# A change to a kernel

A Trainium2 kernel in Tile for eight cores. Each change is traced through the code before it is run; then its result is given, and at the end why.

## The inputs

From the reference program:

~~~python
kernel_name = 'mk_seq_postln_d1_jaxref_r8_7f1e28'
_drawn_inputs = setup_float32
def setup_float32(seed: int=0):
    np.random.seed(seed)
    _w = jnp.asarray
    def _L0_attn_setup():
        import jax, jax.numpy as jnp
        import numpy as np
        HIDDEN = 256
        N_HEADS = 16
        HEAD_DIM = HIDDEN // N_HEADS
        def rotate_half(x):
            x1, x2 = jnp.split(x, 2, axis=-1)
            return jnp.concatenate([-x2, x1], axis=-1)
        key = jax.random.key(0)
        k0, k1, k2, k3, k4 = jax.random.split(key, 5)
        B, S = (1, 256)
        scale = 1.0 / np.sqrt(HIDDEN)
        return {'hidden_states': jax.random.normal(k0, (B, S, HIDDEN), dtype=jnp.float32), 'Wq': jax.random.normal(k1, (HIDDEN, HIDDEN), dtype=jnp.float32) * scale, 'Wk': jax.random.normal(k2, (HIDDEN, HIDDEN), dtype=jnp.float32) * scale, 'Wv': jax.random.normal(k3, (HIDDEN, HIDDEN), dtype=jnp.float32) * scale, 'Wo': jax.random.normal(k4, (HIDDEN, HIDDEN), dtype=jnp.float32) * scale, 'gate': jnp.zeros((1, N_HEADS, 1, 1), dtype=jnp.float32)}
    _L0_attn_in = _L0_attn_setup()
    def _L0_ffn_setup():
        import jax, jax.numpy as jnp
        import numpy as np
        B, S, H = (2, 128, 256)
        E, K, F = (8, 2, 176)
        N_SHARED = 2
        FS = F * N_SHARED
        ROUTED_SCALE = 1.0
        def _swiglu_mlp(x, wg, wu, wd):
            return jax.nn.silu(x @ wg.T) * (x @ wu.T) @ wd.T
        key = jax.random.key(0)
        ks = jax.random.split(key, 8)
        def w(k, shape, fan_in):
            return jax.random.normal(k, shape, jnp.float32) * (1.0 / np.sqrt(fan_in))
        return {'hidden_states': jax.random.normal(ks[0], (B, S, H), jnp.float32), 'gate_weight': w(ks[1], (E, H), H), 'w_gate': w(ks[2], (E, F, H), H), 'w_up': w(ks[3], (E, F, H), H), 'w_down': w(ks[4], (E, H, F), F), 'sw_gate': w(ks[5], (FS, H), H), 'sw_up': w(ks[6], (FS, H), H), 'sw_down': w(ks[7], (H, FS), FS)}
    _L0_ffn_in = _L0_ffn_setup()
    _d = {'L0_attn_hidden_states': _L0_attn_in['hidden_states'], 'L0_attn_Wq': _L0_attn_in['Wq'], 'L0_attn_Wk': _L0_attn_in['Wk'], 'L0_attn_Wv': _L0_attn_in['Wv'], 'L0_attn_Wo': _L0_attn_in['Wo'], 'L0_attn_gate': _L0_attn_in['gate'], 'L0_ffn_gate_weight': _L0_ffn_in['gate_weight'], 'L0_ffn_w_gate': _L0_ffn_in['w_gate'], 'L0_ffn_w_up': _L0_ffn_in['w_up'], 'L0_ffn_w_down': _L0_ffn_in['w_down'], 'L0_ffn_sw_gate': _L0_ffn_in['sw_gate'], 'L0_ffn_sw_up': _L0_ffn_in['sw_up'], 'L0_ffn_sw_down': _L0_ffn_in['sw_down']}
    _x0 = _d['L0_attn_hidden_states']
    _d['L0_attn_hidden_states'] = jax.random.normal(jax.random.fold_in(jax.random.key(0), 1), (4, 512, 256), dtype=_x0.dtype)
    del _x0
    return _d
def setup_float32(seed=0):
    import zlib
    import numpy as np
    out = dict(_drawn_inputs(seed))
    spreads = {'L0_attn_gate': (0.0, 0.742)}
    factors = {}
    for name, (base, spread) in spreads.items():
        noise = np.random.default_rng([zlib.crc32(name.encode()), seed]).standard_normal(out[name].shape)
        drawn = base * np.exp(spread * noise) if base else spread * noise
        out[name] = jnp.asarray(drawn.astype(out[name].dtype))
    for name, factor in factors.items():
        out[name] = (out[name] * factor).astype(out[name].dtype)
    return out
def setup_inputs():
    return {k: jnp.asarray(v).astype(jnp.bfloat16) for k, v in setup_float32(0).items()}
~~~

## The kernel

This version passes the check below.

~~~python
import numpy as np
import ml_dtypes
from concourse import bass, mybir
from concourse.libnrt import PhysicalAddress
from concourse.replica_groups import get_dma_mask_from_physical, logical_to_physical_core_id
BF = mybir.dt.bfloat16
F32 = mybir.dt.float32
AF = mybir.ActivationFunctionType
OP = mybir.AluOpType
ET = mybir.EngineType
NH, HD, H = 16, 16, 256
E, F, FS = 8, 176, 352
NT = 14
LIM = 70.0
def input_shard_spec():
    return {"L0_attn_hidden_states": (("core_a", "core_b"), None, None)}
def _bf(a):
    return np.ascontiguousarray(np.asarray(a, np.float32).astype(ml_dtypes.bfloat16))
def _constants():
    inv = 1.0 / 10000.0 ** (np.arange(0, H, 2, dtype=np.float32) / np.float32(H))
    fr = np.arange(512, dtype=np.float32)[None, :] * inv[:, None]
    cos, sin = np.cos(fr), np.sin(fr)
    rope = np.stack([cos, sin], 1)
    rope = np.concatenate([rope, rope[:, :, :256]], 2)
    sel = np.zeros((16, 11, 128), np.float32)
    for j in range(11):
        for p in range(128):
            sel[(128 * j + p) // F, j, p] = 1.0
    return _bf(rope), _bf(sel.reshape(16, -1))
def kernel(tc, ins, outs):
    nc = tc.nc
    x = ins["L0_attn_hidden_states"]
    out = outs[0]
    rope_np, sel_np = _constants()
    rope_d = nc.inline_tensor(rope_np, name="rope_tab")
    sel_d = nc.inline_tensor(sel_np, name="sel_tab")
    PE, ACT, DVE = ET.PE, ET.Activation, ET.DVE
    U32 = mybir.dt.uint32
    with (
        tc.sbuf_pool(name="sb", bufs=1) as sb,
        tc.sbuf_pool(name="wk", bufs=2) as wk,
        tc.psum_pool(name="ps", bufs=2) as ps,
    ):
        def big(name, shape, dt=F32):
            return ps.tile(shape, dt, name=name, tag="s", bufs=2)
        def side_bank(name, shape, dt=F32):
            return ps.tile(shape, dt, name=name, tag="c", bufs=2)
        def acc_bank(name, shape, dt=F32):
            return ps.tile(shape, dt, name=name, tag="pv", bufs=1)
        def y_bank(name, shape, dt=F32):
            return ps.tile(shape, dt, name=name, tag="y", bufs=1)
        T = {}
        for name, shape in (
            ("xT", [128, 2, 512]), ("xo", [128, 2, H]), ("rope", [128, 2, 512]), ("ident", [128, 128]),
            ("hmask", [128, 8, 128]), ("warm", [128, 256]), ("hm", [128, 8]), ("gt", [128, NH]), ("gwn", [8, H]),
            ("sel", [128, 11 * 128]), ("swdn", [128, 2, 384]), ("wdn", [128, 2, E, F]),
            ("va", [128, 4, NH, HD + 2]), ("cwp", [128, 2, 128]),
            ("wTg", [128, 2, E * F]), ("wTu", [128, 2, E * F]), ("wTsg", [128, 2, 384]), ("wTsu", [128, 2, 384]),
            ("nWq", [128, 2, H]), ("nWk", [128, 2, H]), ("nWv", [128, 2, H]), ("nWo", [128, 2, H]),
            ("tWq", [128, 2, H]), ("tWk", [128, 2, H]), ("tWv", [128, 2, H]),
            ("q_r", [128, 2, 256]), ("k_r", [128, 2, 512]), ("kf", [128, 2, 512]), ("qf", [128, 2, 256]),
            ("mblk", [128, 2, 144]), ("woT", [128, 2, H]), ("gwT", [128, 2, 8]), ("wdT", [128, NT, H]),
            ("kft", [128, 4, 2, 128]), ("t1", [128, 2, NH, HD]), ("x1", [128, 2, H]), ("yo", [128, 2, H]),
            ("x1T", [128, 2, 2, 128]), ("cwT", [128, 2, 128]), ("recv", [128, 2, 8, H]),
        ):
            T[name] = sb.tile(shape, BF, name=name)
        xT, xo, rope, ident, hmask, warm, hm = (T[k] for k in ("xT", "xo", "rope", "ident", "hmask", "warm", "hm"))
        q_r, k_r, va, kf, qf, mblk = (T[k] for k in ("q_r", "k_r", "va", "kf", "qf", "mblk"))
        woT, gwT, wdT, t1, x1, yo, x1T, cwT, recv, sel, cwp = (
            T[k] for k in ("woT", "gwT", "wdT", "t1", "x1", "yo", "x1T", "cwT", "recv", "sel", "cwp")
        )
        scr = sb.tile([128, 1], F32, name="scr")
        cst = sb.tile([128, 8], F32, name="cst")
        gg = sb.tile([128, 2, NH], F32, name="gg")
        ggr = sb.tile([128, NH], F32, name="ggr")
        def halves(a):
            return a.rearrange("(q p) c -> p q c", p=128)
        wd_flat = T["wdn"][:].rearrange("p c e f -> p c (e f)")
        pvs = {}
        V = {}
        qh = {}
        raws = {}
        def start():
            nc.vector.memset(warm[:].bitcast(U32), 0)
            nc.vector.memset(hm[:], 1.0)
            nc.vector.memset(ident[:], 1.0)
            nc.scalar.dma_start(out=T["nWq"][:], in_=halves(ins["L0_attn_Wq"]))
            nc.scalar.dma_start(out=T["nWk"][:], in_=halves(ins["L0_attn_Wk"]))
            nc.scalar.activation(scr[:], warm[:, 0:1], AF.Exp)
            nc.gpsimd.affine_select(
                out=ident[:], in_=ident[:], pattern=[[-1, 128]], base=0, channel_multiplier=1,
                compare_op=OP.is_equal, fill=0.0,
            )
            nc.gpsimd.affine_select(
                out=hm[:], in_=hm[:], pattern=[[-HD, 8]], base=0, channel_multiplier=1, compare_op=OP.is_ge, fill=0.0
            )
            nc.gpsimd.affine_select(
                out=hm[:], in_=hm[:], pattern=[[HD, 8]], base=HD - 1, channel_multiplier=-1, compare_op=OP.is_ge, fill=0.0
            )
            for arm in tc.SwitchCoreId([ET.SP], n=128):
                o = (arm.logical % 2) * 256
                nc.sync.dma_start_transpose(out=xT[:, :, 0:256], in_=x[0, o : o + 256, :])
                nc.sync.dma_start(out=rope[:], in_=rope_d[:, :, o : o + 512])
                nc.sync.dma_start_transpose(out=xT[:, :, 256:512], in_=x[0, 256 - o : 512 - o, :])
                nc.sync.dma_start(out=xo[:], in_=halves(x[0, o : o + 256, :]))
            nc.gpsimd.dma_start(out=T["nWv"][:], in_=halves(ins["L0_attn_Wv"]))
            nc.gpsimd.dma_start(
                out=T["gt"][:], in_=ins["L0_attn_gate"].rearrange("a h b c -> (a b c) h").to_broadcast([128, NH])
            )
            nc.gpsimd.dma_start(out=T["gwn"][:], in_=ins["L0_ffn_gate_weight"][:, :])
            nc.gpsimd.dma_start(out=T["nWo"][:], in_=halves(ins["L0_attn_Wo"]))
            nc.vector.memset(sel[:].bitcast(U32), 0)
            nc.vector.memset(T["swdn"][:, :, FS:], 0.0)
            for k in ("wTsg", "wTsu"):
                nc.vector.memset(T[k][:, :, FS:], 0.0)
            nc.vector.memset(va[:, :, :, HD + 1 : HD + 2], 1.0)
            nc.vector.memset(cst[:, 0:1], -0.5)
            nc.vector.memset(cst[:, 1:2], 1e-5)
            nc.vector.memset(cwp[:], 0.0)
            nc.vector.tensor_copy(hmask[:], hm[:].unsqueeze(2).to_broadcast([128, 8, 128]))
            nc.gpsimd.dma_start(out=sel[0:16, :], in_=sel_d[:, :])
            nc.gpsimd.dma_start(out=T["swdn"][:, :, 0:FS], in_=halves(ins["L0_ffn_sw_down"]))
            for hc in range(2):
                nc.sync.dma_start(
                    out=T["wdn"][:, hc],
                    in_=ins["L0_ffn_w_down"][:, hc * 128 : (hc + 1) * 128, :].rearrange("e p f -> p e f"),
                )
            nc.sync.dma_start_transpose(out=T["wTg"][:], in_=ins["L0_ffn_w_gate"].rearrange("e f h -> (e f) h"))
            nc.sync.dma_start_transpose(out=T["wTu"][:], in_=ins["L0_ffn_w_up"].rearrange("e f h -> (e f) h"))
            nc.sync.dma_start_transpose(out=T["wTsg"][:, :, 0:FS], in_=ins["L0_ffn_sw_gate"][:, :])
            nc.sync.dma_start_transpose(out=T["wTsu"][:, :, 0:FS], in_=ins["L0_ffn_sw_up"][:, :])
            for hc in range(2):
                nc.sync.dma_start_transpose(out=wdT[:, 0:11, hc * 128 : (hc + 1) * 128], in_=wd_flat[:, hc, :])
                nc.sync.dma_start_transpose(out=wdT[:, 11:14, hc * 128 : (hc + 1) * 128], in_=T["swdn"][:, hc, :])
            pwm = y_bank("pwm", [128, 256])
            for _ in range(10):
                nc.tensor.matmul(pwm[:], lhsT=warm[:, 0:128], rhs=warm[:], start=True, stop=True)
        def wtrans(k, eng, alloc):
            p = alloc("pw", [128, 2, H], BF)
            for oc in range(2):
                for hc in range(2):
                    nc.tensor.transpose(
                        p[:, hc, oc * 128 : (oc + 1) * 128], T["n" + k][:, oc, hc * 128 : (hc + 1) * 128], ident[:]
                    )
            eng(T["t" + k][:], p[:])
        def proj(wname, tok0, alloc):
            p = alloc("pq", [128, 2, 256])
            for dc in range(2):
                for hc in range(2):
                    nc.tensor.matmul(
                        p[:, dc, :], lhsT=T["t" + wname][:, hc, dc * 128 : (dc + 1) * 128],
                        rhs=xT[:, hc, tok0 : tok0 + 256], start=(hc == 0), stop=(hc == 1),
                    )
            raws[wname, tok0] = p
        def copy_raw(wname, tok0):
            raw = sb.tile([128, 2, 256], BF, name="raw%s%d" % (wname, tok0))
            nc.scalar.copy(raw[:], raws[wname, tok0][:])
            return raw
        def rot(raw, tok0, dst, dst0, dc, eng=nc.vector):
            a = wk.tile([128, 256], BF, name="ra")
            b = wk.tile([128, 256], BF, name="rb")
            eng.tensor_tensor(out=a[:], in0=raw[:, dc, :], in1=rope[:, 0, tok0 : tok0 + 256], op=OP.mult)
            eng.tensor_tensor(out=b[:], in0=raw[:, 1 - dc, :], in1=rope[:, 1, tok0 : tok0 + 256], op=OP.mult)
            eng.tensor_tensor(
                out=dst[:, dc, dst0 : dst0 + 256], in0=a[:], in1=b[:], op=OP.add if dc else OP.subtract
            )
        def mask_q(qt, dc, h0=0, h1=8, eng=nc.vector):
            if (qt, dc) not in qh:
                qh[qt, dc] = sb.tile([128, 8, 128], BF, name="qh%d%d" % (qt, dc))
            eng.tensor_tensor(
                out=qh[qt, dc][:, h0:h1, :],
                in0=q_r[:, dc, qt * 128 : (qt + 1) * 128].unsqueeze(1).to_broadcast([128, h1 - h0, 128]),
                in1=hmask[:, h0:h1, :], op=OP.mult,
            )
        def values(t2, alloc, eng):
            p = alloc("pv_", [128, 2, H])
            for i in range(2):
                tt = t2 * 2 + i
                for hc in range(2):
                    nc.tensor.matmul(
                        p[:, i, :], lhsT=xT[:, hc, tt * 128 : (tt + 1) * 128], rhs=T["tWv"][:, hc, :],
                        start=(hc == 0), stop=(hc == 1),
                    )
            eng(va[:, t2 * 2 : t2 * 2 + 2, :, 0:HD], p[:].rearrange("p t (h d) -> p t h d", h=NH))
        sc, ex_ = {}, {}
        def scores(u):
            qt, j = divmod(u, 8)
            dc, h0 = j // 4, 2 * (j % 4)
            s = big("s", [128, 4, 2, 128])
            for kt in range(4):
                nc.tensor.matmul(
                    s[:, kt], lhsT=k_r[:, dc, kt * 128 : (kt + 1) * 128], rhs=qh[qt, dc][:, h0 : h0 + 2, :],
                    start=True, stop=True,
                )
            sc[u] = s
        def exps(u):
            e = wk.tile([128, 4, 2, 128], BF, name="e", bufs=4)
            nc.scalar.activation(e[:], sc.pop(u)[:], AF.Exp, scale=0.25)
            ex_[u] = e
        def pv_unit(u):
            qt, j = divmod(u, 8)
            e = ex_.pop(u)
            if qt not in pvs:
                pvs[qt] = (y_bank if qt else acc_bank)("pv%d" % qt, [128, NH, HD + 1])
            for hh in range(2):
                h = 2 * j + hh
                for kt in range(4):
                    nc.tensor.matmul(
                        pvs[qt][:, h, :], lhsT=e[:, kt, hh, :], rhs=va[:, kt, h, 0 : HD + 1], start=(kt == 0), stop=(kt == 3)
                    )
        def check_sq():
            V["sq"] = {}
            for src, n in ((q_r, 256), (k_r, 512)):
                V["sq"][n] = sb.tile([128, 2, n], BF, name="sq%d" % n)
                nc.gpsimd.tensor_tensor(out=V["sq"][n][:], in0=src[:], in1=src[:], op=OP.mult)
        def check_norm():
            pn = y_bank("pn", [128, 6, 2, 8])
            for n, t0, nt in ((256, 0, 2), (512, 2, 4)):
                for t in range(nt):
                    for dc in range(2):
                        nc.tensor.matmul(
                            pn[:, t0 + t, dc, :], lhsT=V["sq"][n][:, dc, t * 128 : (t + 1) * 128], rhs=hm[:],
                            start=True, stop=True,
                        )
            V["nmax"] = sb.tile([128, 2], BF, name="nmax")
            for i, a in enumerate((pn[:, 0:2], pn[:, 2:6])):
                nc.vector.tensor_reduce(
                    V["nmax"][:, i : i + 1], a.rearrange("p t c h -> p (t c h)"), axis=mybir.AxisListType.X, op=OP.max
                )
        def check_flag():
            pf = y_bank("pf", [1, 2, 128])
            for i in range(2):
                nc.tensor.matmul(pf[:, i, :], lhsT=V["nmax"][:, i : i + 1], rhs=ident[:], start=True, stop=True)
            top = sb.tile([1, 2], F32, name="ntop")
            flag = sb.tile([1, 1], mybir.dt.int32, name="flag")
            nc.vector.tensor_reduce(top[:], pf[:], axis=mybir.AxisListType.X, op=OP.max)
            nc.vector.tensor_scalar(
                out=flag[:], in0=top[:, 0:1], scalar1=top[:, 1:2], scalar2=16.0 * LIM * LIM, op0=OP.mult, op1=OP.is_gt
            )
            V["flag"] = flag
        def read_flag():
            V["reg"] = nc.values_load(V["flag"][:], engines=(PE, ACT, DVE), min_val=0, max_val=1)
        def exact_softmax(qt):
            with tc.If(V["reg"] != 0):
                mx = wk.tile([128, NH], BF, name="fmx")
                for h in range(NH):
                    s = side_bank("fs", [128, 512])
                    nc.tensor.matmul(
                        s[:], lhsT=qh[qt, h // 8][:, h % 8, :], rhs=k_r[:, h // 8, :], start=True, stop=True
                    )
                    nc.vector.tensor_reduce(mx[:, h : h + 1], s[:], axis=mybir.AxisListType.X, op=OP.max)
                pm = side_bank("fpm", [NH, 128], BF)
                nc.tensor.transpose(pm[:], mx[:], ident[:])
                neg = wk.tile([NH, 128], BF, name="fneg")
                nc.vector.memset(neg[:], -1.0)
                mb = wk.tile([NH, NH, 128], BF, name="fmb")
                nc.vector.tensor_tensor(
                    out=mb[:], in0=pm[:].unsqueeze(1).to_broadcast([NH, NH, 128]),
                    in1=ident[0:NH, 0:NH].unsqueeze(2).to_broadcast([NH, NH, 128]), op=OP.mult,
                )
                for h0 in range(0, NH, 4):
                    dc, hh = h0 // 8, h0 % 8
                    po = side_bank("fpo", [4 * (HD + 2), 512])
                    for kt in range(4):
                        s = side_bank("fs", [128, 512])
                        nc.tensor.matmul(
                            s[:], lhsT=k_r[:, dc, kt * 128 : (kt + 1) * 128], rhs=qh[qt, dc][:, hh : hh + 4, :],
                            start=True, stop=False,
                        )
                        nc.tensor.matmul(s[:], lhsT=neg[:], rhs=mb[:, h0 : h0 + 4, :], start=False, stop=True)
                        e = wk.tile([128, 512], BF, name="fe")
                        nc.scalar.activation(e[:], s[:], AF.Exp, scale=0.25)
                        nc.tensor.matmul(
                            po[:], lhsT=va[:, kt, h0 : h0 + 4, :].rearrange("p h e -> p (h e)"), rhs=e[:],
                            start=(kt == 0), stop=(kt == 3),
                        )
                    oT = wk.tile([4 * (HD + 2), 4, 128], BF, name="foT")
                    nc.vector.tensor_copy(oT[:].rearrange("p h t -> p (h t)"), po[:])
                    pt = side_bank("fpt", [128, 4, 90], BF)
                    ptf = pt[:].rearrange("p h e -> p (h e)")
                    for h in range(4):
                        nc.tensor.transpose(ptf[:, h * 72 : (h + 1) * 72], oT[:, h, :], ident[0:72, 0:72])
                    ra = wk.tile([128, 4], F32, name="fra")
                    nc.vector.reciprocal(ra[:], pt[:, :, HD])
                    nc.vector.tensor_tensor(
                        out=V["t2", qt][:, h0 : h0 + 4, :], in0=pt[:, :, 0:HD],
                        in1=ra[:].unsqueeze(2).to_broadcast([128, 4, HD]), op=OP.mult,
                    )
        fx = {}
        def half(t, dc):
            return t[:] if dc is None else t[:, dc, :]
        def feats_exp(src, dc=None):
            key = src is k_r, dc
            fx[key] = sb.tile([128, 512] if src is k_r else [128, 2, 256], BF, name="fx%d%d" % (key[0], dc or 0))
            nc.scalar.activation(fx[key][:], half(src, dc), AF.Exp)
        def feats(src, dst, dc=None):
            key = src is k_r, dc
            r = wk.tile([128, 512] if src is k_r else [128, 2, 256], BF, name="rl%d" % key[0], bufs=1)
            nc.vector.tensor_scalar(out=r[:], in0=half(src, dc), scalar1=0.0, scalar2=None, op0=OP.max)
            nc.vector.tensor_scalar(out=fx[key][:], in0=fx[key][:], scalar1=1.0, scalar2=None, op0=OP.min)
            nc.vector.tensor_tensor(out=half(dst, dc), in0=fx[key][:], in1=r[:], op=OP.add)
        def memory_t(dc):
            pt = side_bank("pkf", [128, 4, 128], BF)
            for t in range(4):
                nc.tensor.transpose(pt[:, t, :], kf[:, dc, t * 128 : (t + 1) * 128], ident[:])
            nc.vector.tensor_copy(T["kft"][:, :, dc, :], pt[:])
        def memory(dc):
            pm = side_bank("pm", [128, 144])
            for tt in range(4):
                nc.tensor.matmul(
                    pm[:], lhsT=T["kft"][:, tt, dc, :],
                    rhs=va[:, tt, dc * 8 : dc * 8 + 8, :].rearrange("p h e -> p (h e)"),
                    start=(tt == 0), stop=(tt == 3),
                )
            nc.vector.tensor_tensor(
                out=mblk[:, dc, :].rearrange("p (h e) -> p h e", h=8), in0=pm[:].rearrange("p (h e) -> p h e", h=8),
                in1=hmask[:, :, 0 : HD + 2], op=OP.mult,
            )
        def gates_exp():
            nc.scalar.activation(gg[:, 0, :], T["gt"][:], AF.Exp, scale=-1.0)
            nc.scalar.activation(gg[:, 1, :], T["gt"][:], AF.Exp, scale=1.0)
        def gates():
            nc.vector.tensor_scalar(
                out=va[:, :, :, HD], in0=gg[:, 1, :].unsqueeze(1).to_broadcast([128, 4, NH]), scalar1=1.0, scalar2=1e30,
                op0=OP.add, op1=OP.min,
            )
            nc.vector.tensor_scalar(out=gg[:, 0, :], in0=gg[:, 0, :], scalar1=1.0, scalar2=None, op0=OP.add)
            nc.vector.reciprocal(ggr[:], gg[:, 0, :])
        def prep_wo():
            p = y_bank("pwo", [128, 2, H + 8], BF)
            for oc in range(2):
                for hc in range(2):
                    nc.tensor.transpose(
                        p[:, hc, oc * 128 : (oc + 1) * 128], T["nWo"][:, oc, hc * 128 : (hc + 1) * 128], ident[:]
                    )
            for hc in range(2):
                nc.tensor.transpose(p[:, hc, H : H + 8], T["gwn"][:, hc * 128 : (hc + 1) * 128], ident[0:8, 0:8])
            V["pwo"] = p
        def copy_wo():
            nc.vector.tensor_copy(woT[:], V["pwo"][:, :, 0:H])
            nc.vector.tensor_copy(gwT[:], V["pwo"][:, :, H : H + 8])
        def lin(qt):
            pm = side_bank("pmo", [128, NH, HD + 2])
            for dc in range(2):
                nc.tensor.matmul(
                    pm[:, dc * 8 : dc * 8 + 8, :].rearrange("p h e -> p (h e)"),
                    lhsT=qf[:, dc, qt * 128 : (qt + 1) * 128], rhs=mblk[:, dc, :], start=True, stop=True,
                )
            ra = wk.tile([128, NH], F32, name="ra0")
            nc.vector.reciprocal(ra[:], pm[:, :, HD + 1])
            nc.vector.tensor_tensor(out=ra[:], in0=ra[:], in1=ggr[:], op=OP.mult)
            nc.vector.tensor_tensor(
                out=t1[:, qt], in0=pm[:, :, 0:HD], in1=ra[:].unsqueeze(2).to_broadcast([128, NH, HD]), op=OP.mult
            )
        def attn_a(qt, h0=0, h1=NH):
            pv = pvs[qt]
            if ("t2", qt) not in V:
                V["t2", qt] = wk.tile([128, NH, HD], BF, name="t2")
            ra = wk.tile([128, NH], F32, name="ra1", bufs=3)
            nc.vector.reciprocal(ra[:, h0:h1], pv[:, h0:h1, HD])
            nc.vector.tensor_tensor(
                out=V["t2", qt][:, h0:h1, :], in0=pv[:, h0:h1, 0:HD],
                in1=ra[:, h0:h1].unsqueeze(2).to_broadcast([128, h1 - h0, HD]), op=OP.mult,
            )
        def attn_s(qt):
            V["pct", qt] = acc_bank("pct", [128, 2, 128])
            for dc in range(2):
                nc.tensor.matmul(
                    V["pct", qt][:, dc, :], lhsT=t1[:, qt, dc * 8 : dc * 8 + 8, :], rhs=ident[:],
                    start=(dc == 0), stop=False,
                )
        def attn_b(qt):
            cT = wk.tile([128, 2, 128], BF, name="cT")
            for dc in range(2):
                nc.tensor.matmul(
                    V["pct", qt][:, dc, :], lhsT=V["t2", qt][:, dc * 8 : dc * 8 + 8, :], rhs=ident[:],
                    start=False, stop=(dc == 1),
                )
            nc.vector.tensor_copy(cT[:], V["pct", qt][:])
            V["cT", qt] = cT
        def ln_a(key, r):
            st = wk.tile([128, 6], F32, name="st")
            mv = wk.tile([128, 2], F32, name="mv")
            nc.vector.bn_stats(st[:], r)
            nc.vector.bn_aggr(mv[:], st[:])
            rs = wk.tile([128, 1], F32, name="rs")
            nc.gpsimd.tensor_tensor(out=rs[:], in0=mv[:, 1:2], in1=cst[:, 1:2], op=OP.add)
            nc.gpsimd.tensor_tensor(out=rs[:], in0=rs[:], in1=cst[:, 0:1], op=OP.pow)
            V[key] = (r, mv, rs)
        def ln_b(key, dst):
            r, mv, rs = V[key]
            nc.vector.tensor_scalar(out=dst, in0=r, scalar1=mv[:, 0:1], scalar2=rs[:], op0=OP.subtract, op1=OP.mult)
        def attn_c(qt):
            po = side_bank("po", [128, H])
            nc.tensor.matmul(po[:], lhsT=ident[:], rhs=xo[:, qt, :], start=True, stop=False)
            for dc in range(2):
                nc.tensor.matmul(po[:], lhsT=V["cT", qt][:, dc, :], rhs=woT[:, dc, :], start=False, stop=(dc == 1))
            ln_a(("l1", qt), po[:])
        def attn_d(qt):
            ln_b(("l1", qt), x1[:, qt, :])
        def ready():
            nc.vector.tensor_copy(recv[0:1, 0, 0, 0:1], x1[0:1, 0, 0:1])
        def router_a(qt):
            pt = side_bank("pxt", [128, 2, 128], BF)
            for hc in range(2):
                nc.tensor.transpose(pt[:, hc, :], x1[:, qt, hc * 128 : (hc + 1) * 128], ident[:])
            nc.vector.tensor_copy(x1T[:, qt], pt[:])
        def router_b(qt):
            pr = side_bank("pr", [128, 8])
            for hc in range(2):
                nc.tensor.matmul(pr[:], lhsT=x1T[:, qt, hc, :], rhs=gwT[:, hc, :], start=(hc == 0), stop=(hc == 1))
            t = {k: wk.tile([128, n], F32, name="rt_" + k) for k, n in
                 (("top", 8), ("th", 8), ("dn", 8), ("ex", 8), ("sel2", 8), ("zs", 1), ("nm", 1), ("den", 1))}
            t["lg"] = pr if qt else wk.tile([128, 8], F32, name="rt_lg")
            if qt == 0:
                nc.vector.tensor_copy(t["lg"][:], pr[:])
            nc.vector.max(out=t["top"][:], in_=pr[:])
            nc.vector.tensor_scalar(out=t["nm"][:], in0=t["top"][:, 0:1], scalar1=-0.5, scalar2=None, op0=OP.mult)
            V["rt", qt] = t
        def router_exp(qt):
            t = V["rt", qt]
            nc.scalar.activation(t["th"][:], t["lg"][:], AF.Tanh, bias=t["nm"][:], scale=0.5)
        def router_w(qt):
            t = V["rt", qt]
            nc.vector.tensor_scalar(out=t["dn"][:], in0=t["th"][:], scalar1=-1.0, scalar2=1.0, op0=OP.mult, op1=OP.add)
            nc.vector.reciprocal(t["dn"][:], t["dn"][:])
            nc.vector.scalar_tensor_tensor(
                out=t["ex"][:], in0=t["th"][:], scalar=1.0, in1=t["dn"][:], op0=OP.add, op1=OP.mult,
                accum_out=t["zs"][:],
            )
        def router_v(qt):
            t = V["rt", qt]
            nc.vector.scalar_tensor_tensor(
                out=t["sel2"][:], in0=t["lg"][:], scalar=t["top"][:, 1:2], in1=t["ex"][:], op0=OP.is_ge, op1=OP.mult,
                accum_out=t["den"][:],
            )
            den = t["den"]
            nc.vector.scalar_tensor_tensor(out=den[:], in0=t["zs"][:], scalar=1e-20, in1=den[:], op0=OP.mult, op1=OP.add)
        def router_u(qt):
            t = V["rt", qt]
            den = t["den"]
            nc.vector.reciprocal(den[:], den[:])
            nc.vector.tensor_scalar(out=cwp[:, qt, 0:8], in0=t["sel2"][:], scalar1=den[:], scalar2=None, op0=OP.mult)
        def router_t(qt):
            pc = side_bank("pcw", [128, 128], BF)
            nc.tensor.transpose(pc[:], cwp[:, qt, :], ident[:])
            nc.vector.tensor_copy(cwT[:, qt], pc[:])
        m = {}
        def units(u0):
            return min(4, NT - u0)
        def gate_up(qt, u0, part=None, lo=0, hi=4, alloc=big):
            n = units(u0)
            if ("p", qt, u0) not in m:
                m["p", qt, u0] = alloc("pgu", [128, 2, 4 if alloc is big else n, 128])
            p = m["p", qt, u0]
            for ki, k in enumerate(("g", "u")):
                if part is not None and ki != part:
                    continue
                for i in range(lo, min(hi, n)):
                    j = u0 + i
                    for hc in range(2):
                        lw = (
                            T["wT" + k][:, hc, j * 128 : (j + 1) * 128] if j < 11
                            else T["wTs" + k][:, hc, (j - 11) * 128 : (j - 10) * 128]
                        )
                        nc.tensor.matmul(p[:, ki, i, :], lhsT=lw, rhs=x1T[:, qt, hc, :], start=(hc == 0), stop=(hc == 1))
        def copy_gu(qt, u0):
            n = units(u0)
            c = wk.tile([128, 2, n, 128], BF, name="gu", bufs=1)
            nc.vector.tensor_copy(c[:], m["p", qt, u0][:])
            m["p", qt, u0], m["u", qt, u0] = c, c[:, 1]
        def up_unit(qt, u0, eng):
            n = units(u0)
            u = wk.tile([128, 4, 128], BF, name="mu", bufs=3)
            eng(u[:, 0:n], m["p", qt, u0][:, 1, 0:n])
            m["u", qt, u0] = u
        def act_unit(qt, u0):
            n, p = units(u0), m["p", qt, u0]
            a = wk.tile([128, 4, 128], BF, name="ma", bufs=3)
            nc.scalar.activation(a[:, 0:n], p[:, 0, 0:n], AF.Silu)
            if ("u", qt, u0) not in m:
                up_unit(qt, u0, nc.scalar.copy)
            m["au", qt, u0] = (a, m["u", qt, u0])
        def glu(qt, u0, eng=nc.vector):
            n, (a, u) = units(u0), m["au", qt, u0]
            b = wk.tile([128, 4, 128], BF, name="mb", bufs=4)
            eng.tensor_tensor(out=b[:, 0:n], in0=a[:, 0:n], in1=u[:, 0:n], op=OP.mult)
            m["b", qt, u0] = b
        def weight_b(qt, u0, alloc=acc_bank):
            pb = alloc("pb", [128, 4, 128])
            for i in range(min(4, 11 - u0)):
                nc.tensor.matmul(
                    pb[:, i, :], lhsT=sel[:, (u0 + i) * 128 : (u0 + i + 1) * 128], rhs=cwT[:, qt], start=True, stop=True
                )
            m["pb", qt, u0] = pb
        def copy_pb(qt, u0):
            n = min(4, 11 - u0)
            c = wk.tile([128, 4, 128], BF, name="pbc")
            nc.scalar.copy(c[:, 0:n], m["pb", qt, u0][:, 0:n])
            m["pb", qt, u0] = c
        def weigh(qt, u0):
            n = min(4, 11 - u0)
            hT = wk.tile([128, 4, 128], BF, name="mh", bufs=3)
            nc.vector.tensor_tensor(
                out=hT[:, 0:n], in0=m["b", qt, u0][:, 0:n], in1=m["pb", qt, u0][:, 0:n], op=OP.mult
            )
            m["h", qt, u0] = hT
        def down(qt, u0, last=False):
            if ("py", qt) not in V:
                V["py", qt] = (side_bank if qt else y_bank)("py", [128, H])[:]
            py = V["py", qt]
            if u0 == 12:
                nc.tensor.matmul(py, lhsT=ident[:], rhs=x1[:, qt, :], start=True, stop=False)
            for i in range(units(u0)):
                j = u0 + i
                src = m["h" if j < 11 else "b", qt, u0]
                nc.tensor.matmul(py, lhsT=src[:, i, :], rhs=wdT[:, j, :], start=False, stop=(last and i == units(u0) - 1))
        with tc.manual_schedule(engines={ACT}):
            with tc.manual_schedule(engines={PE, DVE, ET.Pool}):
                start()
                wtrans("Wq", nc.scalar.copy, big)
                wtrans("Wk", nc.vector.tensor_copy, big)
                proj("Wq", 0, y_bank)
                proj("Wk", 0, side_bank)
                rot(raws["Wq", 0], 0, q_r, 0, 0)
                mask_q(0, 0, 0, 4, eng=nc.gpsimd)
                k0 = copy_raw("Wk", 0)
                proj("Wk", 256, big)
                k1 = copy_raw("Wk", 256)
                wtrans("Wv", nc.scalar.copy, acc_bank)
                rot(k0, 0, k_r, 0, 0)
                rot(k0, 0, k_r, 0, 1, nc.gpsimd)
                rot(k1, 256, k_r, 256, 0)
                gates_exp()
                values(0, side_bank, nc.scalar.copy)
                scores(0)
                mask_q(0, 0, 4, 8)
                values(1, side_bank, nc.vector.tensor_copy)
                gates()
                rot(raws["Wq", 0], 0, q_r, 0, 1)
                rot(k1, 256, k_r, 256, 1)
                mask_q(0, 1)
                side = {
                    0: lambda: mask_q(1, 0, eng=nc.gpsimd),
                    1: lambda: (check_sq(), mask_q(1, 1, eng=nc.gpsimd)),
                    2: lambda: (prep_wo(), feats_exp(k_r, 0), feats(k_r, kf, 0), copy_wo()),
                    3: lambda: (memory_t(0), feats_exp(k_r, 1), feats(k_r, kf, 1)),
                    4: lambda: (memory(0), check_norm()),
                    5: lambda: (memory_t(1), check_flag(), feats_exp(q_r), feats(q_r, qf)),
                    6: lambda: memory(1),
                    7: lambda: lin(0),
                    8: lambda: (read_flag(), attn_a(0), exact_softmax(0)),
                    9: lambda: (attn_s(0), attn_b(0)),
                    10: lambda: attn_c(0),
                    11: lambda: lin(1),
                    12: lambda: attn_d(0),
                    13: lambda: router_a(0),
                    14: lambda: (router_b(0), gate_up(0, 12, alloc=side_bank), copy_gu(0, 12)),
                    15: lambda: (attn_a(1, 0, 12), ready(), attn_s(1), router_exp(0), gate_up(0, 0, 0)),
                }
                for g in range(16):
                    exps(g)
                    if g == 8:
                        pv_unit(7)
                    if g + 1 < 16:
                        scores(g + 1)
                    if g and g != 8:
                        pv_unit(g - 1)
                    if g in side:
                        side[g]()
                pv_unit(15)
                attn_a(1, 12, 16)
                gate_up(0, 0, 1)
                exact_softmax(1)
                nc.scalar.activation(scr[:], warm[:, 0:1], AF.Silu)
                attn_b(1)
                router_w(0)
                act_unit(0, 12)
                act_unit(0, 0)
                gate_up(0, 4, 0)
                attn_c(1)
                router_v(0)
                router_u(0)
                gate_up(0, 4, 1)
                act_unit(0, 4)
                router_t(0)
                glu(0, 12, nc.gpsimd)
                gate_up(0, 8)
                act_unit(0, 8)
                glu(0, 0)
                weight_b(0, 0)
                down(0, 12)
                attn_d(1)
                weigh(0, 0)
                router_a(1)
                weight_b(0, 4, side_bank)
                glu(0, 4)
                weigh(0, 4)
                gate_up(1, 12)
                act_unit(1, 12)
                glu(1, 12, nc.gpsimd)
                router_b(1)
                router_exp(1)
                down(0, 0)
                gate_up(1, 0)
                act_unit(1, 0)
                weight_b(0, 8)
                glu(0, 8)
                weigh(0, 8)
                router_w(1)
                router_v(1)
                router_u(1)
                down(0, 4)
                gate_up(1, 4)
                act_unit(1, 4)
                router_t(1)
                down(0, 8, True)
                weight_b(1, 0)
                glu(1, 0)
                weigh(1, 0)
                gate_up(1, 8)
                act_unit(1, 8)
                weight_b(1, 4, side_bank)
                ln_a(("l2", 0), V["py", 0])
                glu(1, 4)
                weigh(1, 4)
                weight_b(1, 8)
                down(1, 12)
                down(1, 0)
                glu(1, 8)
                weigh(1, 8)
                ln_b(("l2", 0), yo[:, 0, :])
                down(1, 4)
                down(1, 8, True)
            outr = out[:, :, :].flatten_outer_dims().rearrange("(r q p) c -> q p r c", r=8, q=2)
            with tc.collective(replica_groups=[list(range(8))], shared_outs=[recv[:]], sems=2) as cc:
                for qt in range(2):
                    if qt == 1:
                        ln_a(("l2", 1), V["py", 1])
                        ln_b(("l2", 1), yo[:, 1, :])
                    nc.scalar.dma_start(out=outr[qt, :, 0, :], in_=yo[:, qt, :])
                    for arm in tc.SwitchCoreId([ET.Pool, ET.SP], n=256):
                        node = arm.pa.node_id
                        rank = arm.logical % 8
                        first = arm.logical - rank
                        phys = [logical_to_physical_core_id(first + r, node, trn_type="TRN2") for r in range(8)]
                        if rank:
                            pa = PhysicalAddress.from_phys(phys[0])
                            cc.remote_dma(
                                recv[:, qt, rank, :], yo[:, qt, :], remote_sem=cc.sems[qt], pid=pa.pnc, routing_id=pa.rid,
                                dma_engine_mask=get_dma_mask_from_physical(phys[rank], phys[0]),
                            )
                        else:
                            if qt == 0:
                                cc.wait_entry_barrier(synchronizes=[recv[:]])
                            n = sum(get_dma_mask_from_physical(p, phys[0]).bit_count() for p in phys[1:])
                            cc.wait_inc(cc.sems[qt], n, acquire=[recv[:, qt]])
                            nc.sync.dma_start(out=outr[qt, :, 1:8, :], in_=recv[:, qt, 1:8, :])
~~~

## The check

Each version is built for the chip and then run in the instruction-level simulator with its race detector on. The run must end, and the outputs must be finite and agree with the reference within bounds. A version can fail by a data race, a semaphore race, a deadlock, NaN or inf, wrong values, a read of memory that it has not written, or a refusal by the build. The simulator fills memory that was never written with NaN and refuses most reads of bytes that still belong to an earlier tile. Tile gives a tile its slot at its first write; tiles of one tag take their slots in the order in which the code first writes them, while other ready work may be reordered; a deadlock over slots is found when the kernel is built.

## Change 1, to the kernel above

~~~diff
--- before.py
+++ after.py
@@ -134,7 +134,7 @@
                 nc.sync.dma_start_transpose(out=wdT[:, 11:14, hc * 128 : (hc + 1) * 128], in_=T["swdn"][:, hc, :])
             pwm = y_bank("pwm", [128, 256])
             for _ in range(10):
-                nc.tensor.matmul(pwm[:], lhsT=warm[:, 0:128], rhs=warm[:], start=True, stop=True)
+                nc.tensor.matmul(pwm[:], lhsT=warm[32*(_%4):32*(_%4)+32, 0:128], rhs=warm[32*(_%4):32*(_%4)+32], start=True, stop=True)
         def wtrans(k, eng, alloc):
             p = alloc("pw", [128, 2, H], BF)
             for oc in range(2):
~~~

### Trace

1. The diff has one hunk, in `start()`. In the ten-trip warm-up loop, both operands of `nc.tensor.matmul(pwm[:], ...)` change from all 128 partitions of `warm` to 32 partitions at `32*(_%4)`. The places touched are `warm` (SBUF, [128, 256] BF), `pwm` (PSUM, tag "y", bufs=1) and the PE instruction stream. No pool tag, semaphore or output shape changes.

2. Index arithmetic. Trip 0 takes `warm[0:32]`, trip 1 `warm[32:64]`, trip 2 `warm[64:96]`, trip 3 `warm[96:128]`, trip 4 returns to 0:32, and trip 9 gives 9 % 4 = 1, so 32:64. `lhsT` is [32, 128] and `rhs` is `warm[32k:32k+32]`, which is [32, 256] with the column dim left whole. K=32 on both sides, M=128, N=256, and the output [128, 256] matches. The name `_` is the Python loop counter, so the expression evaluates.

3. Are the bytes written? `nc.vector.memset(warm[:].bitcast(U32), 0)` covers all 128 partitions and all 512 bytes of each, and it comes first in `start()`. Every slice lies inside that, so the uninitialised-read question closes.

4. Are the operands legal? Start partitions 0, 32, 64 and 96 are the ones the Trainium skill's TensorE page allows for a tile's row position, and `lhsT` and `rhs` start at the same partition in each trip. The output starts at partition 0 with 128 columns, so the column position is 0. N=256 fp32 is 1024 bytes, within one 2 KiB bank. Nothing here asks for a refusal.

5. Do values matter? `pwm` is never read; the next user of tag "y" is `proj("Wq", 0, y_bank)`, whose first matmuls carry `start=(hc == 0)`. The product is zero with either K, and every warm-up matmul has `start=True`. The numbers therefore cannot reach an output.

6. What does the PE do with these ten instructions? Before the change each used K=128, all four row groups, so each matmul occupied the same rows as its predecessor. After it, trip 0 occupies row group 0, trip 1 row group 1, trip 2 row group 2, trip 3 row group 3. The TensorE page states that matmuls in distinct row groups run concurrently, with starts about 4 ns apart. Trips 0 to 3 are therefore four row tiles in flight together, each streaming 256 columns.

7. Where do they write? All to `pwm[:]`: one tile, one bank, partitions 0 to 127, all four quadrants, the same 256 columns. Is there a wait between them? The loop writes none. Tile's bank tracker serialises pairs of two different engines; for two TensorE instructions it leaves queue order only, with different row tiles as the stated exception. The rotation makes every adjacent pair (0-1, 1-2, ..., 8-9) such a pair.

8. Does in-order matmul completion rescue this? The TensorE page does say matmuls start and end in program order, which could suggest that the last write wins. But the Trainium skill's PSUM page says that two TensorE writes from different row tiles of one tiling mode into one bank × quadrant raise the collision error, measured as error 1004 at four or more fp32 columns. Here there are 256 columns, and software has to supply the synchronisation. Program order is thus no closure, and identical zero data does not change that it is a bank conflict.

9. Other small-K matmuls in the printed code: `prep_wo` transposes `T["gwn"]` with K=8 into the bank that also takes K=128 transposes. Those start at partition 0, and the K=128 ones cover row group 0 too, so they share rows and do not run as disjoint row tiles. The new loop is the only place with disjoint row groups on one bank.

10. Slots: `pwm` is still first written at its first matmul and released after the tenth, so the order of tag "y" is unchanged. No wait or release is removed, and no cycle over slots arises.

11. Weighing: shapes, alignment, initialisation, values and slots all close. One place does not: consecutive warm-up matmuls from different row tiles write the same bank and quadrants with nothing but queue order between them. It is present on every schedule, since the ten are adjacent on PE in program order, and it is met near the start of the kernel. With the race detector on, the expected first failure is a PSUM bank conflict between TensorE writes, a data race.

Verdict before the run: it fails with a data race (chance of passing: 12 in 100).

### Result

The version failed with a data race.

~~~text
concourse.bass_interp.WorkerRaceCondition: Worker process crashed during simulation: 1 (exit code 1), 2 (exit code 1), 3 (exit code 1), 4 (exit code 1), 5 (exit code 1), 6 (exit code 1), 7 (exit code 1), 8 (exit code 1)
Worker 1 raised bass_rust.PsumBankConflict: PSUM bank conflict (core 0): PE WRITE(pwm_698) and the earlier PE WRITE(pwm_698) both use PSUM bank 0, partitions 0-31, and nothing orders them: the earlier instruction is PE instruction #2 and engine PE is only synchronized with PE instructions through #0. PSUM collision: two Tensor Engine matmuls from different row tiles (stationary operands at SBUF partitions 0 and 32, tiling mode 32x128) write the same PSUM bank quadrant (partitions 0-127 and 0-127) without ordering. The PE array runs different row tiles of one tiling mode concurrently; on trn2 t [cut]
Prior Instruction I-699 :  PE Matmult out=[dt.float32@pwm_698_set:[[256, 128], [1, 256]]] in=[dt.bfloat16@warm_108_set:[[256, 32], [1, 256]], dt.bfloat16@warm_108_set:[[256, 32], [1, 128]]] start_tensor_calc=True stop_tensor_calc=True tile_size=(32, 128) tile_position=(0, 0) ldweights=False  layer=timed_kernel
Current Instruction I-700 :  PE Matmult out=[dt.float32@pwm_698_set:[[256, 128], [1, 256]]] in=[dt.bfloat16@warm_108_set+8192:[[256, 32], [1, 256]], dt.bfloat16@warm_108_set+8192:[[256, 32], [1, 128]]] start_tensor_calc=True stop_tensor_calc=True tile_size=(32, 128) tile_position=(32, 0) ldweights=False  layer=timed_kernel
Prior Instruction Traceback:
File "kernel.py", line 520, in kernel
start()
File "kernel.py", line 137, in start
nc.tensor.matmul(pwm[:], lhsT=warm[32*(_%4):32*(_%4)+32, 0:128], rhs=warm[32*(_%4):32*(_%4)+32], start=True, stop=True)
~~~

## Trying a fix

Steps 7 and 8 found it: I-699 and I-700 are trips 0 and 1, row tiles 0 and 32 of mode 32x128, both writing `pwm_698` in bank 0. The patch gives each row tile its own bank; all eight are allotted, so tags y, pv and c supply four.

~~~diff
--- before.py
+++ after.py
@@ -133,7 +133,7 @@
                 nc.sync.dma_start_transpose(out=wdT[:, 0:11, hc * 128 : (hc + 1) * 128], in_=wd_flat[:, hc, :])
                 nc.sync.dma_start_transpose(out=wdT[:, 11:14, hc * 128 : (hc + 1) * 128], in_=T["swdn"][:, hc, :])
-            pwm = y_bank("pwm", [128, 256])
+            pwm = [alloc("pwm", [128, 256]) for alloc in (y_bank, acc_bank, side_bank, side_bank)]
             for _ in range(10):
-                nc.tensor.matmul(pwm[:], lhsT=warm[32*(_%4):32*(_%4)+32, 0:128], rhs=warm[32*(_%4):32*(_%4)+32], start=True, stop=True)
+                nc.tensor.matmul(pwm[_%4][:], lhsT=warm[32*(_%4):32*(_%4)+32, 0:128], rhs=warm[32*(_%4):32*(_%4)+32], start=True, stop=True)
         def wtrans(k, eng, alloc):
             p = alloc("pw", [128, 2, H], BF)
~~~

Trips four apart share both bank and row tile; all others use different banks. Tags y, pv and two slots of c are empty at that point, and PSUM stays at 4 + 2 + 1 + 1 = 8 banks, so no slot cycle arises. The remaining risk is the handover of these banks to the K=128 projections and transposes, which cover all four row groups in another tiling mode and should not count as a separate row tile of mode 32x128. Chance of passing: 87 in 100.

The patched version passed the check.

The run found no race, and the handover of the four banks to the K=128 work is accepted; the patched version was not run on a chip. The patch cures the fault: all ten trips and the rotation stay, for three more tiles. The forecast's "all others use different banks" is false: trips 0 and 8, and 1 and 9, also share a bank, with the same row tile.

## Why change 1 failed

The rule is in the message and the Trainium skill's PSUM page: different row tiles of one tiling mode run concurrently, and two TensorE writes from them into one bank quadrant without ordering collide. The loop before the change used all 128 partitions, so its matmuls shared every row group.

The fault would also show on a chip: the PSUM page measures error 1004 at four or more columns, even though these zero products are never read.

The trace in hindsight. The verdict was right. Step 7 decided it, and step 8 refused to let in-order completion stand as the missing synchronisation. The message bears that out: matching zero data and an unread result do not excuse the overlap. Step 9's listing of small-K matmuls is short, but the others, such as `neg` with K=16 and `oT` with K=72, also start at partition 0, so its finding holds. The patched version still has them and passes.

To carry over. When a change slices matmul operands to different 32-partition starts, check that no two row tiles of one tiling mode write the same PSUM bank quadrant unless something orders the writes; TensorE queue order is not enough between such row tiles, even for unread warm-up results.
